# A change to a kernel

A Trainium2 kernel in raw Bass. Each change is traced through the code before it is run; then its result is given, and at the end why.

## The inputs

From the reference program:

~~~python
kernel_name = 'mk_flamingo_gated_d2_seqx_r4_4aa9a5'
~~~

The reference program's inputs, by name, type and shape:

~~~text
x: float32 [16, 256, 256]
ctx_768: float32 [16, 256, 192]
mask_BxS2_bk0: bool [16, 256]
g_xattn: float32 [2]
g_ffn: float32 [2]
L0_xattn_ln_x_g: float32 [192]
L0_xattn_ln_x_b: float32 [192]
L0_xattn_ln_l_g: float32 [256]
L0_xattn_ln_l_b: float32 [256]
L0_xattn_qn_g: float32 [64]
L0_xattn_kn_g: float32 [64]
L0_xattn_Wq: float32 [256, 256]
L0_xattn_Wkv: float32 [512, 192]
L0_xattn_Wlkv: float32 [512, 256]
L0_xattn_Wo: float32 [256, 256]
L0_xattn_bo: float32 [256]
L0_ffn_Wg: float32 [8, 256]
L0_ffn_W1: float32 [8, 352, 256]
L0_ffn_W2: float32 [8, 352, 256]
L0_ffn_W3: float32 [8, 256, 352]
L0_ffn_Ws1: float32 [352, 256]
L0_ffn_Ws2: float32 [352, 256]
L0_ffn_Ws3: float32 [256, 352]
L1_xattn_Wq: float32 [256, 256]
L1_xattn_bq: float32 [256]
L1_xattn_Wk: float32 [192, 256]
L1_xattn_bk: float32 [256]
L1_xattn_Wv: float32 [192, 256]
L1_xattn_bv: float32 [256]
L1_ffn_w_red: float32 [256, 16]
L1_ffn_wg: float32 [8, 16]
L1_ffn_W1: float32 [8, 256, 512]
L1_ffn_b1: float32 [8, 512]
L1_ffn_W2: float32 [8, 512, 256]
L1_ffn_b2: float32 [8, 256]
~~~

## The kernel

This version passes the check below. Parts that the changes do not touch are left out, as marked.

~~~python
import itertools
import numpy as np
import concourse.bass as bass
from concourse import mybir
from contextlib import ExitStack
F32 = mybir.dt.float32
F16 = mybir.dt.float16
I32 = mybir.dt.int32
U8 = mybir.dt.uint8
ALU = mybir.AluOpType
ACT = mybir.ActivationFunctionType
AX = mybir.AxisListType
ds = bass.ds
P = 128
B, S, C = 16, 256, 256
# ... lines 16 to 19 left out
NT = B * T
NTOK = B * S
E = 8
CTX_CHUNKS = [(0, P), (P, DC - P)]
F0 = 352
F0_CHUNKS = [(0, P), (P, P), (2 * P, F0 - 2 * P)]
F1 = 512
F1P = F1 + 16
REG = NTOK + P
SHARED = E * REG
DUMMY0 = SHARED + NTOK
DUMMY1 = E * REG
WSCALE = 64.0
ROUTED0 = 2 * NT + E - 1
ROUTED1 = NT + E - 1
# ... lines 35 to 41 stand in the diff
    def __init__(self, eng, sem, base=0):
        self.eng, self.sem, self.base, self.n = eng, sem, base, 0
    def link(self, ins):
        self.mark(ins)
        self.wait()
    def mark(self, ins):
        self.n += 1
        ins.then_inc(self.sem, 1)
    def wait(self):
        self.eng.wait_ge(self.sem, self.base + self.n)
def phase_semaphore(nc, g, name):
    g["semaphores"].append(nc.alloc_semaphore(name=name))
    return g["semaphores"][-1]
def end_of_phase(nc, g):
    nc.clear_and_free_semaphores(g["semaphores"])
    nc.all_engine_barrier()
    g["semaphores"] = []
def program(nc, a, out):
    root = ExitStack()
    with root:
        def sb(name, shape, dt=F32, ctx=root):
            return ctx.enter_context(nc.sbuf_tensor(name, shape, dt))
        def sem(name, ctx=root):
            return ctx.enter_context(nc.semaphore(name))
        def dram(name, shape, dt=F32):
            return nc.dram_tensor(name, shape, dt, kind="Internal").ap()
# ... lines 68 to 70 left out
        g["z1"] = dram("z1_rows", (DUMMY1 + E * P, W1))
# ... lines 72 to 89 left out
        g["padding"] = sb("padding_rows", [P, W1])
        with ExitStack() as l1:
# ... lines 92 to 101 left out
            g["b1"], g["b2"] = right("b1_rows", [P, E * F1]), right("b2_rows", [P, E * C])
            phase_layer1(nc, a, g, out)
            end_of_phase(nc, g)
def on_left(nc, ctx):
    return lambda name, shape, dt=F32: ctx.enter_context(nc.sbuf_tensor(name, shape, dt))
def on_right(nc, ctx):
    return lambda name, shape, dt=F32: ctx.enter_context(nc.sbuf_tensor(name, shape, dt, side="right"))
def phase_constants(nc, a, g):
    with ExitStack() as c:
# ... lines 111 to 113 left out
        with nc.Block() as block:
# ... lines 115 to 123 left out
            def _(v):
# ... lines 125 to 127 left out
                v.memset(g["padding"][:], 0.0)
# ... lines 129 to 131 left out
                v.memset(g["padding"][:, NUMBER:NUMBER + 1], float(NTOK))
# ... lines 133 to 147 left out
class Weights:
# ... lines 149 to 159 left out
    def pieces(self, j, q):
        expert = j - q
        yield self.stage1[q][:, :], P, self.F, self.high1, self.low1, q * self.EW * self.F + expert * (self.F // 2)
        for _, rows, chunk, place in self.second[q]:
            yield self.stage2[q][0:rows, place * C:(place + 1) * C], rows, C, self.high2, self.low2, chunk * self.EW * C + expert * (C // 2)
    def load(self, sp, j, q):
        sp.wait_ge(self.low_done, count(j - 1))
        sp.dma_start(self.stage1[q][:], self.first_rows[ds(j * P, P), :]).then_inc(self.landed[q], 16)
        for row, rows, _, place in self.second[q]:
            sp.dma_start(self.stage2[q][0:rows, place * C:(place + 1) * C],
                         self.second_rows[ds((j - q) * (F0 // 2) + row, rows), :]).then_inc(self.landed[q], 16)
    def high(self, act, j, q):
# ... lines 172 to 174 left out
        for stage, rows, width, high, _, at in self.pieces(j, q):
            ins = act.activation(high[0:rows, ds(at, width)], stage, ACT.Copy, scale=WSCALE)
        ins.then_inc(self.high_done, 1)
    def low(self, v, j, q):
        v.wait_ge(self.high_done, j + 1)
        for stage, rows, width, high, low, at in self.pieces(j, q):
            ins = v.scalar_tensor_tensor(low[0:rows, ds(at, width)], stage, WSCALE, high[0:rows, ds(at, width)], ALU.mult, ALU.subtract)
        ins.then_inc(self.low_done, 1)
class NextWeights:
# ... lines 184 to 196 left out
    def load(self, eng, i, q):
        if not isinstance(i, int) or i >= 4:
            eng.wait_ge(self.low_done, i - 2)
            eng.sem_inc(self.g["carried_a"], 1)
        if q < 2:
            rows = self.first_rows[ds((i - q) * (P // 4), P), q * C:(q + 1) * C]
        else:
            rows = self.second_rows[ds((i - q) * (P // 2) + (q - 2) * P, P), :]
        eng.dma_start(self.stage[q][:], rows).then_inc(self.landed[q], 16)
    def high(self, act, i, q):
# ... lines 207 to 209 left out
        act.activation(high[:, ds(at, C)], self.stage[q][:], ACT.Copy, scale=WSCALE).then_inc(self.high_done, 1)
    def low(self, v, i, q):
        high, low, at = self.place(i, q)
        v.wait_ge(self.high_done, i + 1)
        v.scalar_tensor_tensor(low[:, ds(at, C)], self.stage[q][:], WSCALE, high[:, ds(at, C)], ALU.mult, ALU.subtract).then_inc(self.low_done, 1)
# ... lines 215 to 218 left out
def over_batches(eng, first, step, last=B - 3, peeled=4, stop=B + 2):
# ... lines 220 to 222 left out
    with eng.Fori(peeled, end - 1, 2) as n:
# ... lines 224 to 227 left out
class Route:
    def __init__(self, nc, g, take, tag, K, SL, PR, RUN, rows, wg):
        self.nc, self.g, self.K, self.SL, self.PR, self.RUN, self.rows, self.wg = nc, g, K, SL, PR, RUN, rows, wg
        sb = lambda n, s, d=F32: take(f"{tag}_{n}", s, d)
# ... lines 232 to 249 left out
        self.zrow = [sb(f"z_halves{p}", [P, T, rows.shape[1]]) for p in range(2)]
# ... lines 251 to 258 left out
        if K == 1:
            self.number = sb("token_numbers", [P, T])
# ... lines 261 to 277 left out
    def pool_rstd(self, pool, n):
        ch = Chain(pool, self.pool_step, n * 2)
        pool.wait_ge(self.stats_ready, n + 1)
        ch.link(pool.tensor_tensor(self.rstd[:], self.mv[:, :, 1], self.g["epst"][:, 0:T], ALU.add))
# ... lines 282 to 301 left out
    def act_z_high(self, act, n, p, shared):
# ... lines 303 to 306 left out
        for t in range(T):
            ins = act.activation(self.zhalf[p][t][:, 0:C], self.z[:, t, :], ACT.Copy)
# ... lines 309 to 320 left out
    def act_cols(self, act, n, bank):
        act.wait_ge(self.logits_ready, count(n))
        act.wait_ge(self.z_turned, n + 1)
        act.activation(self.zT[:], bank, ACT.Copy).then_inc(self.cols_ready, 1)
# ... lines 325 to 341 left out
    def vector_choose(self, v, n, p, logits, beside=None):
# ... lines 343 to 353 left out
        for k in range(self.K):
# ... lines 355 to 359 left out
            if k == 0 and self.K == 2:
                link(v.scalar_tensor_tensor(self.work[:], self.oh[0][:], -BIG, self.L[:], ALU.mult, ALU.add))
                src = self.work
        if self.K == 2:
            ch.link(v.tensor_tensor(self.A[:], self.oh[0][:], self.oh[1][:], ALU.add))
# ... lines 365 to 372 left out
    def vector_slots(self, v, n, p, prefix, beside=None):
# ... lines 374 to 382 left out
        link(v.tensor_reduce(self.sum[:], self.ex[:, :, 0:E], AX.X, ALU.add))
        link(v.reciprocal(self.sum[:], self.sum[:]))
        if self.K == 1:
            v.wait_ge(self.z_high, n + 1)
            ch.mark(v.tensor_scalar(self.zrow[p][:, :, SCALE], self.sum[:], self.g["gate"][:, 3:4], 1.0 / WSCALE, ALU.mult, ALU.mult))
            ch.mark(v.tensor_copy(self.zrow[p][:, :, NUMBER], self.number[:]))
            ch.mark(v.tensor_scalar(self.number[:], self.number[:], float(S), None, ALU.add))
        else:
            ch.mark(v.tensor_copy(self.PR[:, ds(n * T, T), 0], self.sum[:]))
            ch.mark(v.tensor_tensor(self.PR[:, ds(n * T, T), 1], self.sum[:], self.ex[:, :, E], ALU.mult))
        v.wait_ge(self.prefix_ready, n + 1)
        link(v.tensor_tensor(self.pos[:], prefix[:, 0:T, :], self.RUN[:].unsqueeze(1).to_broadcast([P, T, E]), ALU.add))
        ch.mark(v.tensor_tensor(self.RUN[:], self.RUN[:], prefix[:, T, :], ALU.add))
        for k in range(self.K):
# ... lines 397 to 399 left out
            link(v.tensor_reduce(self.slf[:, :, k], self.eq[:], AX.X, ALU.add))
        if self.K == 2:
            ch.mark(v.tensor_copy(self.SL[:, ds(n * T, T), :], self.slf[:]))
# ... lines 403 to 405 left out
    def act_tokens(self, act, n, p):
# ... lines 407 to 409 left out
        act.activation(self.zrow[p][:, :, TOKEN:TOKEN + C], self.g["XR"][:, ds(n * T, T), :], ACT.Copy).then_inc(self.tokens_copied, 1)
    def pool_scatter(self, pool, n, p):
# ... lines 412 to 416 left out
        for k in range(self.K):
            for t in range(T):
                pool.indirect_dma_start(self.rows, bass.IndirectOffsetOnAxis(ap=self.idx[p][:, k, t:t + 1], axis=0),
                                        self.zrow[p][:, t, :], None).then_inc(self.scattered[p], 16)
    def finish(self, eng, shared):
        for p in range(2):
            eng.wait_ge(self.scattered[p], (B // 2) * self.K * T * 16)
            if shared:
                eng.wait_ge(self.stored[p], (B // 2) * 16)
class Table:
    def __init__(self, nc, g, layer, space, name, tiles=None, at=0, full=False, rest_of=None):
        self.g, self.layer, self.at, self.full = g, layer, at, full
        self.RUN, self.routed, self.dummy, self.rows = ((g["RUN0"], ROUTED0, DUMMY0, g["z0"]), (g["RUN1"], tiles, DUMMY1, g["z1"]))[layer]
        self.tiles = tiles = TILES0 if layer == 0 else tiles
        self.layer0 = 1 - layer
# ... lines 432 to 435 left out
        def take(*shape, dt=F32):
            size = int(np.prod(shape))
            z = next(z for z, (x, at) in enumerate(left) if at + size <= x.shape[1])
# ... lines 439 to 441 left out
            return x.rearrange("p (a b) -> p a b", b=shape[-1]) if len(shape) == 2 else x
        self.after, self.part, self.more = take(self.routed, E1), take(self.routed, E1), take(E, NT)
        self.tiota, self.tf, self.jiota, self.jf = take(tiles, dt=I32), take(tiles), take(NT, dt=I32), take(NT)
        self.cnt, self.scan, self.before, self.base, self.steps = take(E), take(E1), take(E1), take(E1), take(E1)
# ... lines 446 to 448 left out
        self.iotas, self.numbered, self.step, self.run_ready, self.padded, self.ready = (sem(x) for x in ("iotas", "numbered", "step", "run_ready", "padded", "ready"))
# ... lines 450 to 461 left out
    def vector_link(self, v, i):
        RUN, g, tiles, routed, E1 = self.RUN, self.g, self.tiles, self.routed, self.E1
        tf, jf, cnt, more, scan, before, base, steps = self.tf, self.jf, self.cnt, self.more, self.scan, self.before, self.base, self.steps
        after, part, row, ex = self.after, self.part, self.row, self.ex
# ... lines 466 to 472 left out
        if i == 0:
            if self.full:
                ch.mark(v.scalar_tensor_tensor(cnt, RUN[:], float(1 - P), self.start, ALU.add, ALU.subtract))
# ... lines 476 to 482 left out
        elif i == 2:
            ch.mark(v.tensor_reduce(before[:, 1:E1], more, AX.X, ALU.add))
        elif i == 3:
            ch.mark(tt(scan[:, 1:E1], before[:, 1:E1], before[:, 0:E], ALU.add))
        elif i == 4:
            ch.mark(tt(before[:, 2:E1], scan[:, 2:E1], scan[:, 0:E - 1], ALU.add))
        elif i == 5:
            ch.mark(tt(before[:, 5:E1], before[:, 5:E1], before[:, 1:5], ALU.add))
        elif i == 6:
            ch.mark(v.scalar_tensor_tensor(base, before, -float(P), base, ALU.mult, ALU.add))
# ... lines 493 to 499 left out
        elif i == 8:
            ch.mark(tt(after, tf[:, 0:routed].unsqueeze(2).to_broadcast(full), before.unsqueeze(1).to_broadcast(full), ALU.is_ge))
            if self.full:
                ch.mark(tt(self.next_start, self.next_start, self.start, ALU.add))
        elif i == 9:
            ch.mark(tt(part, after, steps.unsqueeze(1).to_broadcast(full), ALU.mult))
            ch.mark(v.tensor_reduce(ex[:, first:tiles], after[:, :, 1 - self.layer0:E], AX.X, ALU.add))
        elif i == 10:
            ch.mark(v.tensor_reduce(row[:, first:tiles], part, AX.X, ALU.add))
        elif i == 11:
            ch.mark(v.scalar_tensor_tensor(row[:, first:tiles], tf[:, 0:routed], float(P), row[:, first:tiles], ALU.mult, ALU.add))
            if self.layer == 0:
                ch.mark(v.tensor_scalar(row[:, 0:first], tf[:, 0:first], float(P), float(SHARED), ALU.mult, ALU.add))
                ch.mark(v.memset(ex[:, 0:first], 0.0))
                ch.mark(v.tensor_scalar(g["base_steps"][:, 0:1], steps[:, 0:1], float(-P * first), None, ALU.add))
                ch.mark(v.tensor_copy(g["base_steps"][:, 1:E], steps[:, 1:E]))
        elif i == 12:
            ch.mark(v.tensor_copy(g["tabrow"][:, self.at:self.at + tiles], row[0:1, :]))
            ch.mark(v.tensor_copy(g["tabexp"][:, self.at:self.at + tiles], ex[0:1, :]))
        else:
            v.sem_inc(self.ready, 1)
    def vector_table(self, v, beside=lambda i: None):
        for i in range(self.LINKS):
# ... lines 523 to 532 stand in the diff
    NS1 = DC - P
    with ExitStack() as c:
        attention = ExitStack()
        attention_right = on_right(nc, attention)
        sb = lambda n, s, d=F32: attention_right(f"a0_{n}", s, d)
        pb = lambda n: c.enter_context(nc.psum_tensor(f"a0_{n}", [P, 512], F32))
        sem = lambda n: phase_semaphore(nc, g, f"a0_{n}")
        halves = lambda n, shape: [sb(f"{n}_{x}", shape, F16) for x in ("high", "low")]
        wg, bo, gate64 = sb("wg", [P, KC, E]), sb("bo", [P, C]), sb("gate_over_64", [P, 1])
        rs, on = sb("o_rsum", [P, T, H]), sb("o_norm", [P, T, C])
        wos, onTs = halves("wo", [P, KC, C]), halves("o_cols", [P, KC, S])
        rt = Route(nc, g, attention_right, "r0", 2, g["SL0"], g["PR0"], g["RUN0"], g["z0"], wg)
        weights, dummies_padded = Weights(nc, g, a, attention_right), sem("dummies_padded")
        pm = [sb(f"probs{i}", [P, 4, S]) for i in range(2)]
        va = [sb(f"v_ones{p}", [P, 4, H, D + 1]) for p in range(2)]
        qTs = [halves(f"q_cols{p}", [P, 2, S]) for p in range(2)]
# ... lines 549 to 577 left out
        with ExitStack() as early:
            table = Table(nc, g, 0, [on_right(nc, early)("table_space", [P, 2560])[:]], "t0")
# ... lines 580 to 607 left out
        with nc.Block() as block:
            @block.sync
            def _(sp):
                def load(m, p):
                    sp.wait_ge(landed[p], count((m - p) * 16))
                    sp.dma_start(g["XR"][:, ds(m * T, T), :], a["x"][ds(m * S, S), :].rearrange("(t p) c -> p t c", p=P)).then_inc(landed[p], 16)
                    sp.wait_ge(s1_norm, count(m - 1))
                    sp.dma_start(cin[p][:], a["ctx"][ds(m * S, S), :].rearrange("(t p) c -> p t c", p=P)).then_inc(landed[p], 16)
                def store(m, p):
                    sp.wait_ge(rt.z_low, m + 1)
                    sp.dma_start(g["z0"][ds(m * S + SHARED, S), :].rearrange("(t p) c -> p t c", p=P), rt.zrow[p][:]).then_inc(rt.stored[p], 16)
# ... lines 619 to 631 left out
                def tile_step(s, q, filling):
                    ex.sp_step(sp, s, q)
                def shared_tile(s):
                    m = (s + 3) // T
                    sp.wait_ge(rt.stored[m % 2], 16 * (m // 2 + 1))
                    tile_step(s, s % 4, True)
# ... lines 638 to 643 left out
                table.pad(sp, range(E))
                table.finish(sp)
                rt.finish(sp, True)
                sp.wait_ge(dummies_padded, 16 * E)
                sp.wait_ge(table.ready, 1)
                over_tiles(sp, tile_step, TILES0, None, next_weights, HEAD)
                ex.sp_finish(sp)
            @block.gpsimd
            def _(pool):
                def rstd(m):
                    ch = Chain(pool, p1, m * P1)
                    pool.wait_ge(s1_stats, m + 1)
                    ch.link(pool.tensor_tensor(r1[:], mv[:, :, 1], g["epst"][:], ALU.add))
# ... lines 657 to 659 left out
                    ch.link(pool.tensor_tensor(r2[:], r2[:], g["epst"][:, 0:T], ALU.add))
# ... lines 661 to 677 left out
                def step(n, q):
# ... lines 679 to 688 left out
                    if isinstance(n, int) and n == B:
                        pool.wait_ge(pv, 8 * B)
                        table.pool_iotas(pool)
# ... lines 692 to 697 left out
            def _(act):
                act.wait_ge(consts_in, n_consts)
                for w, halved in split:
                    act.activation(halved[0], w, ACT.Copy, scale=WSCALE).then_inc(w_high, 1)
                act.activation(wcs[0][NS1:P, 1, :], wc[0:NS1, 1, :], ACT.Copy, scale=WSCALE).then_inc(w_high, 1)
                def front_lat_cols(m):
                    act.wait_ge(v_done, count(m))
                    act.wait_ge(s1_turned, 2 * m + 1)
                    for k in range(KC):
                        ins = act.activation(lT[:, k, :], RB[0][:, k * S:(k + 1) * S], ACT.Identity, bias=lnb[:, k:k + 1], scale=lng[:, k:k + 1])
                    ins.then_inc(s1_cols, 1)
                def front_ctx_cols(m):
                    act.wait_ge(s1_turned, 2 * m + 2)
                    for k, (o, w) in enumerate(CTX_CHUNKS):
                        ins = act.activation(cT[0:w, k, :], RB[1][0:w, k * S:(k + 1) * S], ACT.Identity, bias=cnb[0:w, k:k + 1], scale=cng[0:w, k:k + 1])
                    ins.then_inc(s1_cols, 1)
                def front_lat_high(m):
                    act.wait_ge(s1_cols, 2 * m + 1)
                    act.activation(lTs[0][:], lT[:], ACT.Copy).then_inc(s1_high, 1)
                def front_ctx_high(m):
                    act.wait_ge(s1_cols, 2 * m + 2)
                    for k, (o, w) in enumerate(CTX_CHUNKS):
                        ins = act.activation(cTs[0][0:w, k, :], cT[0:w, k, :], ACT.Copy)
                    ins.then_inc(s1_high, 1)
                def front_q_tokens(m):
                    act.wait_ge(s1_qn, count(m))
                    act.wait_ge(proj_ready, 4 * m + 1)
                    act.activation(qs[:].rearrange("p h d -> p (h d)"), RB[0][:], ACT.Copy, scale=1.0 / WSCALE).then_inc(freed_act, 1)
                def front_k(m, p, i):
# ... lines 727 to 730 left out
                    act.activation(kT[:, i, :], RB[1 - i][:], ACT.Copy, scale=1.0 / WSCALE)
                    act.activation(kTs[p][0][:, i, :], RB[1 - i][:], ACT.Copy, scale=1.0 / WSCALE).then_inc(freed_act, 1)
                def front_q(m, p):
                    act.wait_ge(s1_qturned, m + 1)
                    act.activation(qTs[p][0][:].rearrange("p k s -> p (k s)"), RB[1][:], ACT.Copy, scale=gqk[:, 0:1]).then_inc(s1_qT, 1)
                def exps_of(m, p, i):
# ... lines 737 to 742 left out
                    for x in range(2):
                        h = 2 * pair + x
                        b = maskf[:, ds(m, 1), jt] if jt < 2 else bias[:, 0:1]
                        act.activation(pm[x][:, jt, :], SC[x][:, 0:S], ACT.Exp, bias=b,
                                       scale=rr[p][:, jt * 4 + h:jt * 4 + h + 1]).then_inc(exps, 1)
                def tail_cols(m):
                    act.wait_ge(s2_wo, count(m))
                    act.wait_ge(s2_turned, m + 1)
                    act.activation(onTs[0][:].rearrange("p k s -> p (k s)"), TA[:], ACT.Copy).then_inc(s2_cols, 1)
# ... lines 752 to 796 left out
                def tile_step(s, q, filling):
                    ex.act_step(act, None, s, q, filling)
                def tile(s):
                    tile_step(s, s % 4, True)
# ... lines 801 to 814 left out
                over_tiles(act, tile_step, TILES0, None, next_weights, HEAD)
            @block.vector
            def _(v):
# ... lines 818 to 821 left out
                def constants():
# ... lines 823 to 832 left out
                    ch.link(v.tensor_scalar(maskf[:], maskf[:], BIG, -BIG, ALU.mult, ALU.add))
                    ch.link(v.tensor_scalar(maskf[:], maskf[:], bias[:, 0:1], None, ALU.add))
# ... lines 835 to 884 left out
                def front_squares(m, p):
# ... lines 886 to 889 left out
                    ch.link(v.tensor_reduce(ss[:, 0:8], sq[:], AX.X, ALU.add))
# ... lines 891 to 920 left out
                def tail_x1(m):
                    ch = chains["tail"]
                    xr = g["XR"][:, ds(m * T, T), :]
                    v.wait_ge(s2_wo, m + 1)
                    ch.link(v.scalar_tensor_tensor(xr, TB[:].rearrange("p (t c) -> p t c", t=T), gate64[:, 0:1], xr, ALU.mult, ALU.add))
                    v.sem_inc(s2_read, 1)
                    ch.link(v.tensor_tensor(xr, xr, bo[:].unsqueeze(1).to_broadcast([P, T, C]), ALU.add))
# ... lines 928 to 988 left out
                def slots_to_results():
# ... lines 990 to 995 left out
                    ch.link(v.tensor_reduce(less[:], sel[:], AX.X, ALU.add))
                    ch.link(v.tensor_tensor(SL, slf[:], less[:], ALU.subtract))
                def tile_step(s, q, filling):
                    if isinstance(s, int) and s == TILES0:
                        slots_to_results()
                    ex.vector_step(v, None, s, q, filling)
                def tile(s):
                    tile_step(s, s % 4, True)
# ... lines 1004 to 1033 left out
                table.vector_numbers(v)
# ... lines 1035 to 1037 left out
                table.vector_table(v, beside_table)
                tile(11)
                over_tiles(v, tile_step, TILES0, None, next_weights, HEAD)
            @block.tensor
            def _(pe):
# ... lines 1043 to 1216 left out
                def tile_step(s, q, filling):
                    ex.pe_step(pe, experts, s, q)
                run = tile_runner(tile_step, experts)
# ... lines 1220 to 1242 left out
                pe.wait_ge(table.ready, 1)
                over_tiles(pe, tile_step, TILES0, experts, next_weights, HEAD)
class XRTile:
    def __init__(self, xr, n):
        self.xr, self.n = xr, n
    def __getitem__(self, k):
        _, t, _ = k
        return self.xr[:, ds(self.n * T + t, 1), :].rearrange("p o c -> p (o c)")
def pad_dummies(sp, g, rows, dummy, done):
    for d in range(E):
        sp.dma_start(rows[dummy + d * P:dummy + (d + 1) * P, :], g["padding"][:, 0:rows.shape[1]]).then_inc(done, 16)
class TileExperts:
    def __init__(self, eng, name, table, n, top, shared):
        self.eng, self.table, self.n, self.top, self.shared = eng, table, n, top, shared
        self.register = [eng.alloc_register(f"{name}{z}") for z in range(4)]
        self.looping, self.loaded = False, {}
    def at(self, i):
        return self.table[0:1, ds(i, 1)]
    def enter_loop(self, s):
        self.looping = True
        for i in (s - 2, s - 1, s):
            self.eng.reg_load(self.register[i % 4], self.at(i))
    def leave_loop(self):
        self.looping, self.loaded = False, {}
    def of(self, k):
# ... lines 1268 to 1272 left out
        if i not in self.loaded:
            self.loaded[i] = self.eng.value_load(self.at(i), min_val=0, max_val=self.top)
        return self.loaded[i]
    def ahead(self):
        if self.looping:
            self.eng.reg_load(self.register[(self.q + 1) % 4], self.at(self.s + 1))
# ... lines 1279 to 1286 left out
def over_tiles(eng, step, n, experts=None, next_weights=None, at=-3, loop=8):
# ... lines 1288 to 1293 left out
    for first, end, filling in loops:
# ... lines 1295 to 1298 left out
        with eng.Fori(first, end - 3, 4) as s:
# ... lines 1300 to 1306 left out
class Experts:
    def __init__(self, nc, g, take, layer, out, firsts, turned, results, next_weights):
        self.g, self.layer, self.out, self.next_weights = g, layer, out, next_weights
        if layer == 0:
            self.tiles, self.F, self.zd, self.yd, self.EW = TILES0, F0, g["z0"], g["y0"], E + 1
            self.first_weights, self.second_weights, self.NF = (g["w13h"], g["w13l"]), (g["w2h"], g["w2l"]), 2
            self.chunks = F0_CHUNKS
        else:
            self.tiles, self.F, self.zd, self.yd, self.EW = ROUTED1, F1, g["z1"], None, E
            self.first_weights, self.second_weights, self.NF = (g["v1h"], g["v1l"]), (g["v2h"], g["v2l"]), 1
            self.chunks = [(k * P, P) for k in range(F1 // P)]
        self.NCH = len(self.chunks)
        self.HW = self.NCH * P
        self.rows = self.zd.shape[0]
        sb = lambda n, s, d=F32: take(f"e{layer}_{n}", s, d)
        sem = lambda n: phase_semaphore(nc, g, f"e{layer}_{n}")
        F, NCH = self.F, self.NCH
        self.NZ = NZ = 4
        self.NY = NY = 2 if layer == 0 else 4
        self.zT = [sb(f"z_cols{p}", [P, 2 * KC, P], F16) for p in range(NZ)]
        self.xh, self.xl = [z[:, 0:KC, :] for z in self.zT], [z[:, KC:2 * KC, :] for z in self.zT]
        self.act_out = sb("act_out", [P, F])
        self.hs = [sb(f"hidden{p}", [P, F]) for p in range(2)]
        self.hh = [sb(f"hidden_high{p}", [P, NCH, P], F16) for p in range(2)]
        self.hl = [sb(f"hidden_low{p}", [P, NCH, P], F16) for p in range(2)]
# ... lines 1332 to 1338 stand in the diff
            self.biased = sem("biased")
        self.GU, self.HT, self.Y = firsts, turned, results
        self.NH = len(turned)
        self.landed, self.stored = [sem(f"landed{p}") for p in range(NZ)], [sem(f"stored{p}") for p in range(NY)]
        self.first_done, self.act_done, self.hidden_done = (sem(x) for x in ("first_done", "act_done", "hidden_done"))
        self.h_turned, self.hhigh, self.hlow, self.y_done, self.y_out = (sem(x) for x in ("h_turned", "hhigh", "hlow", "y_done", "y_out"))
    def next_piece(self, s, ahead, filling):
        return self.layer == 0 and filling and within(s - NextWeights.FIRST + ahead, NextWeights.PIECES)
    def experts_on(self, eng):
        return TileExperts(eng, f"expert{self.layer}_", self.g["tabexp"], self.tiles, self.EW - 1, NT if self.layer == 0 else 0)
    def sp_step(self, sp, s, q):
        i, p = s + 3, (q + 3) % self.NZ
        if within(i, self.tiles):
            if self.layer == 0 and isinstance(i, int) and i < NT:
                r = SHARED + i * P
            else:
                r = sp.value_load(self.g["tabrow"][0:1, ds(i, 1)], min_val=0, max_val=self.rows - P)
            sp.wait_ge(self.first_done, count(i - self.NZ + 1))
            sp.dma_start_transpose(self.zT[p][:], self.zd[ds(r, P), 0:C].bitcast(F16)).then_inc(self.landed[p], 16)
    def sp_finish(self, sp):
        for p in range(self.NY):
            sp.wait_ge(self.stored[p], 16 * len(range(p, self.tiles, self.NY)))
    def pool_step(self, pool, s, q):
# ... lines 1362 to 1368 stand in the diff
            pool.sem_inc(self.g["carried"], 1)
            pool.indirect_dma_start(self.out, bass.IndirectOffsetOnAxis(ap=self.number[p][:], axis=0), self.ys[p][:], None,
                                    bounds_check=NTOK - 1, oob_is_err=False).then_inc(self.stored[p], 16)
    def pe_step(self, pe, experts, s, q):
        layer, NF, F, EW, NCH, NH, C_ = self.layer, self.NF, self.F, self.EW, self.NCH, self.NH, C
        (wh, wl), (uh, ul) = self.first_weights, self.second_weights
        xh, xl = self.xh, self.xl
        i, p, z = s, q % 2, q % self.NZ
        if within(i, self.tiles):
            e = experts.of(0)
            pe.wait_ge(self.hidden_done, count(i - 1))
            pe.wait_ge(self.landed[z], (i - z) * (16 // self.NZ) + 16)
            for k in range(KC):
                for x, w in ((xh, wh), (xh, wl), (xl, wh)):
                    for f in range(NF):
                        off = e * (NF * F) + (k * EW * NF * F + f * F) if layer == 0 else e * (KC * F1P) + k * F1P
                        ins = pe.matmul(self.GU[p][f][:, 0:F], x[z][:, k, :], w[:, ds(off, F)],
# ... lines 1386 to 1396 left out
        if within(i, self.tiles):
            e = experts.of(-2)
            pe.wait_ge(self.y_out, count(i - (0 if layer == 0 else 1)))
            pe.wait_ge(self.hlow, i + 1)
            for n, (o, m) in enumerate(self.chunks):
                off = e * C + n * EW * C if layer == 0 else e * (NCH * C) + n * C
                for x, w in ((self.hh, uh), (self.hh, ul), (self.hl, uh)):
                    ins = pe.matmul(self.Y[p], x[p][0:m, n, :], w[0:m, ds(off, C)],
                                    start=(n == 0 and x is self.hh and w is uh), stop=(n == NCH - 1 and x is self.hl))
            ins.then_inc(self.y_done, 1)
    def act_step(self, act, experts, s, q, filling):
        layer, F, g = self.layer, self.F, self.g
        i, p = s - 3, (q + 1) % 2
        if within(i, self.tiles) and layer == 0:
            act.wait_ge(self.y_out, i + 1)
            act.sem_inc(g["carried_a"], 1)
            act.dma_start(self.yd[ds(i * P, P), :], self.ys[p][:]).then_inc(self.stored[p], 16)
        if self.next_piece(s, NextWeights.AHEAD, filling):
            self.next_weights.load(act, s - NextWeights.FIRST + NextWeights.AHEAD, (q + NextWeights.AHEAD) % 4)
        i, p = s, q % self.NZ
        if within(i, self.tiles) and layer == 1:
# ... lines 1418 to 1424 stand in the diff
        if within(i, self.tiles) and layer == 1:
# ... lines 1426 to 1432 stand in the diff
                act.wait_ge(self.hidden_done, count(i))
                act.wait_ge(self.first_done, i + 1)
                act.activation(self.act_out[:], self.GU[p][0][:, 0:F], ACT.Silu, scale=1.0 / WSCALE).then_inc(self.act_done, 1)
            else:
                act.wait_ge(self.h_turned, count(i - 1))
                act.wait_ge(self.biased, i + 1)
                act.activation(self.hs[p][:], self.act_out[:], ACT.Gelu).then_inc(self.hidden_done, 1)
        i, p = s - 1, (q + 1) % 2
        if within(i, self.tiles):
            act.wait_ge(self.y_done, count(i - 1))
            act.wait_ge(self.h_turned, i + 1)
            act.activation(self.hh[p][:].rearrange("p k s -> p (k s)"), self.HT[p % self.NH][:, 0:self.HW], ACT.Copy).then_inc(self.hhigh, 1)
        i, p = s - 2, q % 2
        if within(i, self.tiles) and layer == 0:
            act.wait_ge(self.stored[p], count((i - p) * 8))
            act.wait_ge(self.y_done, i + 1)
            act.activation(self.ys[p][:], self.Y[p], ACT.Copy, scale=1.0 / WSCALE).then_inc(self.y_out, 1)
        if self.next_piece(s, 0, filling):
            self.next_weights.high(act, s - NextWeights.FIRST, q)
    def vector_step(self, v, experts, s, q, filling):
        layer, F, g = self.layer, self.F, self.g
        i, p = s, q % 2
        if within(i, self.tiles) and layer == 1:
            e = experts.of(0)
            v.wait_ge(self.hidden_done, count(i))
            v.wait_ge(self.first_done, i + 1)
            v.scalar_tensor_tensor(self.act_out[:], self.GU[p][0][:, 0:F], 1.0 / WSCALE, g["b1"][:, ds(e * F, F)], ALU.mult, ALU.add).then_inc(self.biased, 1)
        if layer == 1:
            experts.ahead()
        i, y = s - 3, (q - 3) % self.NY
        if within(i, self.tiles) and layer == 1:
# ... lines 1464 to 1472 stand in the diff
            v.wait_ge(self.act_done, i + 1)
            v.scalar_tensor_tensor(self.hs[p][:], self.GU[p][1][:, 0:F], 1.0 / WSCALE, self.act_out[:], ALU.mult, ALU.mult).then_inc(self.hidden_done, 1)
        i, p = s - 1, (q + 1) % 2
        if within(i, self.tiles):
            v.wait_ge(self.y_done, count(i - 1))
            v.wait_ge(self.hhigh, i + 1)
            v.tensor_tensor(self.hl[p][:].rearrange("p k s -> p (k s)"), self.HT[p % self.NH][:, 0:self.HW],
                            self.hh[p][:].rearrange("p k s -> p (k s)"), ALU.subtract).then_inc(self.hlow, 1)
        if self.next_piece(s, 0, filling):
            self.next_weights.low(v, s - NextWeights.FIRST, q)
def gather(pool, idx, k, t, rows, dst, done):
    pool.indirect_dma_start(dst, None, rows, bass.IndirectOffsetOnAxis(ap=idx[:, k, t:t + 1], axis=0)).then_inc(done, 16)
def phase_layer1(nc, a, g, out):
    with ExitStack() as c:
        sb = lambda n, s, d=F32: c.enter_context(nc.sbuf_tensor(f"a1_{n}", s, d))
# ... lines 1488 to 1511 left out
        full_table = Table(nc, g, 1, [sb("full_table_space", [P, 1024])[:]], "t1_full", tiles=EARLY1, full=True)
        table = Table(nc, g, 1, [sb("table_space", [P, 1280])[:]], "t1", tiles=ROUTED1 - EARLY1, at=EARLY1, rest_of=full_table)
# ... lines 1514 to 1535 left out
        biases = [(g["b1"][:], a["b1"].rearrange("(o e) f -> o (e f)", o=1).to_broadcast([P, E * F1])),
                  (g["b2"][:], a["b2"].rearrange("(o e) f -> o (e f)", o=1).to_broadcast([P, E * C]))]
        n_consts = 16 * len(loads)
        def full_rows_written(eng):
            for p in range(2):
                eng.wait_ge(rt.scattered[p], len(range(p, FULL_FROM + 1, 2)) * T * 16)
        with nc.Block() as block:
            @block.sync
            def _(sp):
                def load_y(m, p):
                    sp.wait_ge(s1_x2, count(m - 1))
                    sp.dma_start(ysh[p][:], g["y0"][ds(m * S, S), :].rearrange("(t p) c -> p t c", p=P)).then_inc(landed_y[p], 16)
                def load_ctx(m, p):
                    sp.wait_ge(s1_turned, count(m - 1))
                    sp.dma_start(cin[p][:], a["ctx"][ds(m * S, S), :].rearrange("(t p) c -> p t c", p=P)).then_inc(landed_c[p], 16)
                def step(n, q):
                    if within(n + 4, B):
                        load_y(n + 4, q)
                    if isinstance(n, int) and n == -4:
                        for dst, src in loads:
                            sp.dma_start(dst, src).then_inc(consts_in, 16)
                    if isinstance(n, int) and n == 2:
                        pad_dummies(sp, g, g["z1"], DUMMY1, dummies_padded)
                    if isinstance(n, int) and n == 0:
                        for dst, src in biases:
                            sp.dma_start(dst, src).then_inc(biases_in, 16)
                    if within(n + 3, B):
                        load_ctx(n + 3, 1 - q)
                over_batches(sp, -4, step, B - 5, stop=B)
                def tile_step(s, q, filling):
                    ex.sp_step(sp, s, q)
# ... lines 1567 to 1576 stand in the diff
                sp.wait_ge(dummies_padded, 16 * E)
                sp.wait_ge(table.ready, 1)
                over_tiles(sp, tile_step, ROUTED1, None, None, EARLY1 - 3, EARLY1)
                ex.sp_finish(sp)
            @block.gpsimd
            def _(pool):
                pool.iota(numbers[:], pattern=[[P, T]], base=0, channel_multiplier=1).then_inc(numbered, 1)
                def fetch(n, p):
                    pool.wait_ge(slots_ready, n + 1)
                    pool.sem_inc(g["carried"], 1)
                    for k in range(2):
                        for t in range(T):
                            gather(pool, idx[p], k, t, g["y0"], yk[p][:, k, t, :], gathered[p])
                def rstd(m):
                    ch = Chain(pool, p1, m * P1)
                    pool.wait_ge(s1_stats, m + 1)
                    ch.link(pool.tensor_tensor(r1[:], mv[:, :, 1], g["epst"][:, 0:T], ALU.add))
# ... lines 1594 to 1596 left out
                def step(n, q):
# ... lines 1598 to 1606 left out
                    if isinstance(n, int) and n == FULL_FROM + 1:
                        full_table.pool_iotas(pool)
                        table.pool_iotas(pool)
# ... lines 1610 to 1614 left out
                def tile_step(s, q, filling):
                    ex.pool_step(pool, s, q)
                def tile(s):
                    tile_step(s, s % 4, False)
# ... lines 1619 to 1630 left out
                over_tiles(pool, tile_step, ROUTED1, None, None, 6, EARLY1)
            @block.scalar
            def _(act):
                act.wait_ge(consts_in, n_consts)
                def joint_weights():
                    act.wait_ge(joined, 1)
                    act.activation(wqk[:].rearrange("p k d -> p (k d)"), WB[:, 0:KC * (DC + 1)], ACT.Copy).then_inc(joint_ready, 1)
                    act.wait_ge(joined, 2)
                    for k, (o, w) in enumerate(D_CHUNKS):
                        ins = act.activation(bqk[0:w, k:k + 1], PJ[0:w, k:k + 1], ACT.Copy)
                    ins.then_inc(joint_ready, 1)
                def columns(m, p):
# ... lines 1643 to 1645 left out
                    act.activation(lT[:].rearrange("p k s -> p (k s)"), BT[:], ACT.Copy)
                    for k, (o, w) in enumerate(CTX_CHUNKS):
                        ins = act.activation(cT[p][0:w, k, :], BC[0:w, k * S:(k + 1) * S], ACT.Copy)
# ... lines 1649 to 1655 left out
                def copy_v(m, p):
                    act.wait_ge(pv, count(m - 1))
                    act.wait_ge(proj_ready, 2 * m + 2)
                    act.activation(vt[p][:].rearrange("p t c -> p (t c)"), BT[:], ACT.Copy).then_inc(v_tokens, 1)
# ... lines 1660 to 1665 left out
                def prob_columns(n):
                    act.wait_ge(pv, count(n))
                    act.wait_ge(p_turned, n + 1)
                    act.activation(pT[:].rearrange("p j s -> p (j s)"), PT[:], ACT.Copy).then_inc(p_cols, 1)
# ... lines 1670 to 1691 left out
                tile_step = lambda s, q, filling: ex.act_step(act, experts, s, q, filling)
                run = tile_runner(tile_step, experts)
# ... lines 1694 to 1698 left out
                rt.act_exp(act, last - 2)
                full_rows_written(act)
                act.wait_ge(full_table.ready, 1)
                tile(0)
                tile(1)
                rt.act_cols(act, last - 1, z_bank)
                rt.act_z_high(act, last - 1, 0, False)
                rt.act_tokens(act, last - 1, 0)
                tile(2)
                tile(3)
                rt.act_exp(act, last - 1)
                rt.act_cols(act, last, z_bank)
                rt.act_z_high(act, last, 1, False)
                rt.act_tokens(act, last, 1)
                tile(4)
# ... lines 1714 to 1721 stand in the diff
            def _(v):
                for x in cT:
                    v.memset(x[ONES:ONES + 1, 1, :], 1.0).then_inc(ones_ready, 1)
                chains = {}
                def router_norms():
                    v.wait_ge(numbered, 1)
                    v.tensor_copy(rt.number[:], numbers[:])
                    v.wait_ge(consts_in, n_consts)
                    ch = Chain(v, cstep)
                    ch.link(v.tensor_tensor(wsq[:], wg1[:], wg1[:], ALU.mult))
                    ch.link(v.tensor_reduce(wnorm[:], wsq[:], AX.X, ALU.add))
                    ch.link(v.tensor_scalar(wnorm[:], wnorm[:], 1e-8, None, ALU.max))
                    v.sem_inc(wg_norms, 1)
                    return ch
                def router_joint(ch):
# ... lines 1737 to 1750 left out
                def slots(m, p):
                    v.wait_ge(gathered[p], count((m - p) * 32))
                    v.tensor_copy(pr[p][:], g["PR0"][:, ds(m * T, T), :])
                    v.tensor_copy(idx[p][:].rearrange("p k t -> p t k"), g["SL0"][:, ds(m * T, T), :]).then_inc(slots_ready, 1)
                def x2_step(m, p, i):
                    xr = g["XR"][:, ds(m * T, T), :]
# ... lines 1757 to 1763 left out
                    if i < 4:
                        ch.mark(v.scalar_tensor_tensor(ysh[p][:, t, :], yk[p][:, k, t, :], pr[p][:, t, k:k + 1], ysh[p][:, t, :], ALU.mult, ALU.add))
                    elif i == 4:
                        ch.mark(v.scalar_tensor_tensor(xr, ysh[p][:], g["gate"][:, 2:3], xr, ALU.mult, ALU.add))
# ... lines 1768 to 1795 left out
                def x3(m):
# ... lines 1797 to 1800 left out
                    for t in range(T):
                        ch.mark(v.scalar_tensor_tensor(xr[:, t, :], O[:, t * C:(t + 1) * C], rs[:, t:t + 1], xr[:, t, :], ALU.mult, ALU.add))
# ... lines 1803 to 1805 left out
                def step(n, q):
# ... lines 1807 to 1828 left out
                    if isinstance(n, int) and n == FULL_FROM + 3:
                        for i in range(12, Table.LINKS):
                            full_table.vector_link(v, i)
                        table.vector_numbers(v)
# ... lines 1833 to 1845 left out
                def beside_early(i):
                    if i == 3:
                        v.wait_ge(biases_in, 32)
                        v.tensor_scalar(g["b2"][:], g["b2"][:], WSCALE, None, ALU.mult).then_inc(ex.scaled, 1)
# ... lines 1850 to 1875 left out
                table.vector_table(v, beside_table)
                for s in range(10, HEAD1):
                    tile(s)
                over_tiles(v, lambda s, q, filling: ex.vector_step(v, experts, s, q, filling), ROUTED1, experts, None, HEAD1, EARLY1)
            @block.tensor
            def _(pe):
# ... lines 1882 to 1976 left out
                tile_step = lambda s, q, filling: ex.pe_step(pe, experts, s, q)
                run = tile_runner(tile_step, experts)
# ... lines 1979 to 2006 left out
                pe.wait_ge(table.ready, 1)
                over_tiles(pe, tile_step, ROUTED1, experts, None, HEAD1, EARLY1)
def lay_out(inputs):
    i = {k: np.asarray(v) for k, v in inputs.items()}
    def columns(*vectors):
        return np.concatenate([np.pad(x, (0, -len(x) % P)).reshape(-1, P) for x in vectors]).T
    T_ = lambda x: np.ascontiguousarray(np.swapaxes(x, -1, -2))
    return {
# ... lines 2015 to 2029 left out
        "v1": i["L1_ffn_W1"], "b1": i["L1_ffn_b1"], "v2": i["L1_ffn_W2"], "b2": i["L1_ffn_b2"],
    }
def kernel(**inputs):
# ... lines 2033 to 2036 left out
    for name, array in lay_out(inputs).items():
        array = np.ascontiguousarray(array)
        arrays[f"in_{name}"] = array
        args[name] = nc.dram_tensor(f"in_{name}", array.shape, mybir.dt.from_np(array.dtype), kind="ExternalInput").ap()
# ... lines 2041 to 2044 left out
~~~

## The check

Each version is built for the chip and then run in the instruction-level simulator with its race detector on. The run must end, and the outputs must be finite and agree with the reference within bounds. A version can fail by a data race, a semaphore race, a deadlock, NaN or inf, wrong values, a read of memory that it has not written, or a refusal by the build. The simulator fills memory that was never written with NaN and refuses most reads of bytes that still belong to an earlier tile. The race detector takes semaphore waits and drains, with what follows from them, as order. Queue order serves between TensorE's matmuls and transposes, except in the row-tile case below; on another engine it does not order a compute instruction's write after an earlier compute instruction's read, whatever the distance. It also counts as data races, when nothing orders them, two engines on one PSUM bank and 32-partition quadrant, reads included; two matmuls from different row tiles of one tiling mode into one bank and quadrant; and two Pool instructions in which different Q7 cores both read or both write the same 16 partitions, the cores being counted from each operand's start partition. A wait on an engine's compute instruction covers its earlier compute instructions. Most reads of SBUF or PSUM bytes last written under another tensor's name are refused, padding included.

## Change 1, to the kernel above

~~~diff
--- before.py
+++ after.py
@@ -35,7 +35,7 @@
 TILES0 = ROUTED0 + NT
 HEAD = 12
 EARLY1, HEAD1, FULL_FROM = 16, 15, B - 5
-TOKEN, NUMBER, SCALE, W1 = C, 2 * C, 2 * C + 1, 2 * C + 2
+NUMBER, SCALE, TOKEN, W1 = C, C + 1, C + 2, 2 * C + 2
 EPS = 1e-5
 BIG = 1e30
 class Chain:
@@ -523,10 +523,11 @@
             self.vector_link(v, i)
             beside(i)
     def pad(self, eng, experts):
+        width = C if self.layer == 0 else TOKEN
         eng.wait_ge(self.run_ready, 1)
         for e in experts:
             r = eng.value_load(self.runi[0:1, e:e + 1], min_val=e * REG, max_val=e * REG + NTOK)
-            eng.dma_start(self.rows[ds(r, P), :], self.g["padding"][:, 0:self.rows.shape[1]]).then_inc(self.padded, 16)
+            eng.dma_start(self.rows[ds(r, P), 0:width], self.g["padding"][:, 0:width]).then_inc(self.padded, 16)
     def finish(self, eng):
         eng.wait_ge(self.padded, 16 * E)
 def phase_layer0(nc, a, g, l1):
@@ -1332,7 +1333,7 @@
         self.ys = [sb(f"y_rows{p}", [P, C]) for p in range(NY)]
         if layer == 1:
             self.offset_ready, self.b2_scaled, self.scaled = sem("offset_ready"), sem("b2_scaled"), sem("scaled")
-            self.tokens = [sb(f"token_rows{p}", [P, W1 - TOKEN]) for p in range(NZ)]
+            self.tokens = [sb(f"token_rows{p}", [P, W1 - NUMBER]) for p in range(NZ)]
             self.yb = [sb(f"y_offset{p}", [P, C]) for p in range(NY)]
             self.number = [sb(f"token_numbers{p}", [P, 1], I32) for p in range(NY)]
             self.tokens_landed = [sem(f"tokens_landed{p}") for p in range(NZ)]
@@ -1362,7 +1363,7 @@
         i, y = s - 1, (q - 1) % self.NY
         if within(i, self.tiles):
             pool.wait_ge(self.b2_scaled, i + 1)
-            pool.tensor_tensor(self.yb[y][:], self.yb[y][:], self.tokens[y][:, 0:C], ALU.add).then_inc(self.offset_ready, 1)
+            pool.tensor_tensor(self.yb[y][:], self.yb[y][:], self.tokens[y][:, TOKEN - NUMBER:W1 - NUMBER], ALU.add).then_inc(self.offset_ready, 1)
         i, p = s - 3, (q - 3) % self.NY
         if within(i, self.tiles):
             pool.wait_ge(self.y_out, i + 1)
@@ -1418,7 +1419,7 @@
             r = act.value_load(g["tabrow"][0:1, ds(i, 1)], min_val=0, max_val=self.rows - P)
             act.wait_ge(self.y_out, count(i - self.NZ + 1))
             act.sem_inc(g["carried_a"], 1)
-            act.dma_start(self.tokens[p][:], self.zd[ds(r, P), TOKEN:W1]).then_inc(self.tokens_landed[p], 16)
+            act.dma_start(self.tokens[p][:], self.zd[ds(r, P), NUMBER:W1]).then_inc(self.tokens_landed[p], 16)
         if layer == 1:
             experts.ahead()
         i, y = s - 1, (q - 1) % self.NY
@@ -1426,7 +1427,7 @@
             e = experts.of(-1)
             act.wait_ge(self.y_out, count(i - self.NY + 1))
             act.wait_ge(self.tokens_landed[y], (i - y) * (16 // self.NZ) + 16)
-            act.activation(self.yb[y][:], g["b2"][:, ds(e * C, C)], ACT.Copy, scale=self.tokens[y][:, SCALE - TOKEN:SCALE - TOKEN + 1]).then_inc(self.b2_scaled, 1)
+            act.activation(self.yb[y][:], g["b2"][:, ds(e * C, C)], ACT.Copy, scale=self.tokens[y][:, SCALE - NUMBER:SCALE - NUMBER + 1]).then_inc(self.b2_scaled, 1)
         i, p = s, q % 2
         if within(i, self.tiles):
             if layer == 0:
@@ -1464,9 +1465,9 @@
             token = self.tokens[y]
             v.wait_ge(self.stored[y], count((i - y) * (16 // self.NY)))
             v.wait_ge(self.offset_ready, i + 1)
-            v.tensor_copy(self.number[y][:], token[:, NUMBER - TOKEN:NUMBER - TOKEN + 1])
+            v.tensor_copy(self.number[y][:], token[:, 0:1])
             v.wait_ge(self.y_done, i + 1)
-            v.scalar_tensor_tensor(self.ys[y][:], self.Y[(q + 1) % 2], token[:, SCALE - TOKEN:SCALE - TOKEN + 1], self.yb[y][:], ALU.mult, ALU.add).then_inc(self.y_out, 1)
+            v.scalar_tensor_tensor(self.ys[y][:], self.Y[(q + 1) % 2], token[:, SCALE - NUMBER:SCALE - NUMBER + 1], self.yb[y][:], ALU.mult, ALU.add).then_inc(self.y_out, 1)
         i, p = s, q % 2
         if within(i, self.tiles) and layer == 0:
             v.wait_ge(self.h_turned, count(i - 1))
@@ -1567,10 +1568,7 @@
                 sp.wait_ge(s1_turned, B)
                 full_rows_written(sp)
                 sp.wait_ge(full_table.ready, 1)
-                for s in range(-3, 8):
-                    tile_step(s, s % 4, False)
-                table.pad(sp, range(E))
-                for s in range(8, EARLY1 - 3):
+                for s in range(-3, EARLY1 - 3):
                     tile_step(s, s % 4, False)
                 table.finish(sp)
                 rt.finish(sp, False)
@@ -1714,8 +1712,11 @@
                 tile(5)
                 tile(6)
                 rt.act_exp(act, last)
+                PADDING = {s: range(2 * (s - 8), 2 * (s - 7)) for s in range(8, 8 + E // 2)}
                 for s in range(7, HEAD1):
                     tile(s)
+                    if s in PADDING:
+                        table.pad(act, PADDING[s])
                 act.wait_ge(table.ready, 1)
                 over_tiles(act, tile_step, ROUTED1, experts, None, HEAD1, EARLY1)
             @block.vector
~~~

### Trace

**Step 1. The diff in order.**
- Constants: `NUMBER, SCALE, TOKEN, W1 = C, C + 1, C + 2, 2 * C + 2`, that is 256, 257, 258, 514. Before they were 512, 513, 256 (TOKEN) and 514. The z1 row width is unchanged.
- `Table.pad`: a new `width`, 256 for layer 0 and 258 for layer 1. Both DMA sides are cut to `0:width`.
- `self.tokens`: width `W1 - NUMBER` = 258, as before (514 − 256).
- `pool_step`: reads token columns 2:258 instead of 0:256.
- `act_step`: the DMA source is now `NUMBER:W1`, columns 256:514 of z1. The scale column goes from 257 to 1.
- `vector_step`: the number comes from column 0 and the scale from column 1.
- SP of layer 1: `table.pad(sp, range(E))` is removed and the two loops are joined into `range(-3, 13)`.
- ACT of layer 1: `PADDING` maps s = 8..11 to expert pairs, with `table.pad(act, ...)` after each such tile.

**Step 2. Do the row's writers agree with the new offsets?** For a routed row, `act_tokens` writes `TOKEN:TOKEN + C` = 258:514. `vector_slots` writes column `SCALE` = 257 and column `NUMBER` = 256. The z halves occupy the first 256 fp32 columns, as read by `self.zd[ds(r, P), 0:C].bitcast(F16)`. The ranges 0:256, 256, 257 and 258:514 tile the 514 columns without overlap. `pool_scatter` sends the whole `zrow[p][:, t, :]`, so a routed row arrives complete.

**Step 3. Readers of `tokens`.** DRAM columns 256:514 land in SBUF columns 0:258. The number is therefore at 0, the scale at `SCALE - NUMBER` = 1 and the token at 2:258. `pool_step` takes `TOKEN - NUMBER:W1 - NUMBER` = 2:258, which is 256 wide and matches `yb`. The fp32 start at column 2 is byte 8 of the tile, a multiple of 4, so it meets the element-alignment rule that the Trainium skill gives under "SBUF — State Buffer". The shapes agree.

**Step 4. The padding source.** `v.memset(g["padding"][:], 0.0)` fills the tile and `v.memset(g["padding"][:, NUMBER:NUMBER + 1], float(NTOK))` puts 4096 in column 256. The cut source `0:258` holds z zeros, number 4096 and scale 0. For layer 0, `width = C` reaches columns 0:256, the only columns that `sp_step` reads from z0.

**Step 5. Does every padding row's byte that is read still get written?** For layer 1 expert e with n routed tokens, r = e * 4224 + n. Routed rows lie below r, and `pad` covers r to r + 127. Formerly it wrote columns 0:514 of those rows; now it writes `self.rows[ds(r, P), 0:width]`, columns 0:258. Columns 258:514 lose that write.

Other printed writers of z1 are these:
- `pool_scatter` writes rows at positions taken from RUN, one per token, hence below r.
- `pad_dummies` writes `rows[dummy + d * P:...]` from `DUMMY1 = E * REG` = 33792 upward, beyond every region. It still writes full width.

No printed line writes columns 258:514 of rows r to r + 127. `g["z1"]` is an Internal DRAM tensor, created by `dram("z1_rows", ...)`, with no initial contents.

**Step 6. Is that part read?** A partial tile of expert e starts at `e * REG + 128 * k` and reads 128 rows. With n = 500, for example, its last tile takes rows 384 to 511, and rows 500 to 511 are padding. ACT does `act.dma_start(self.tokens[p][:], self.zd[ds(r, P), NUMBER:W1])`, all 128 rows and columns 256:514. Columns 258:514 of rows 500 to 511 are read although never written.

The first 16 tiles come from `full_table`, which counts only full tiles through `float(1 - P)`, so they escape. The remaining `ROUTED1 - EARLY1` = 39 − 16 = 23 tiles, with NT = 32, include each expert's partial tile. A run without a partial tile would need all eight counts to be multiples of 128.

**Step 7. Can the unwritten bytes be harmless because padding rows are dropped?** The number 4096 exceeds `bounds_check=NTOK - 1`, so `indirect_dma_start` drops those rows and the output is not reached. The values travel on before that, however. Pool adds `tokens[y][:, 2:258]` into `yb`, and the vector engine adds `yb` to `Y * scale`, with scale 0, into `ys`. A zero scale does not remove an added NaN. The check forbids both the read of unwritten memory and NaN on the way. The DMA read precedes Pool's addition, so the unwritten read is met first.

**Step 8. The moved pads.** `PADDING` gives 8:(0,1), 9:(2,3), 10:(4,5), 11:(6,7). All eight experts are covered once and `range(7, 15)` visits all four keys. `padded` still reaches 16 * 8 = 128, which SP's `table.finish(sp)` awaits. Every pad waits `run_ready` ≥ 1; a repeated wait on a standing value passes.

Could SP block ACT? SP now reaches `table.finish(sp)` after s = 12, having issued loads up to tile 15. ACT tiles 8 to 11 need tiles no later than 11, already issued by then, so this wait closes no cycle.

Could the vector engine block it? ACT stops after tile 8 for `run_ready`, while vector tile 9 needs `hhigh` 9 from ACT tile 9. The place of the `run_ready` increment among the vector tiles is left out, so nothing is concluded.

**Step 9. ACT's reads of padded rows.** ACT's token loads of tile 16 onward need the pads to have landed. The Trainium skill says under "DMA: Bandwidth & Descriptors" that DMAs from one engine do not complete in issue order. Whether ACT's printed waits (`table.ready`, `y_out`, `tokens_landed`) order the pads and scatters before that load is not traced here. The pads still raise the same `padded` semaphore, which SP's `table.finish(sp)` awaits. This stays an open point, weaker than step 6.

**Step 10. Weighing.** The offsets agree and the pad count is whole. The certain fault is the token part of padding rows, which is read by the `tokens` load and no longer written. It occurs on any schedule with a partial tile. The forecast is a failure through reading never-written DRAM, with NaN in `yb` as its direct consequence if the DMA itself is let through.

Verdict before the run: it reads memory that it has not written, or goes out of bounds (chance of passing: 8 in 100).

### Result

The version produced NaN or inf.

~~~text
NonfiniteError: z1_rows has 20224 nan elements, 61.240310077519375%
~~~

## Trying a fix

Steps 5 and 6 found it. The named z1_rows read is 128 × 258 = 33024 elements; 20224 = 79 × 256, or 61.24%: 79 padding rows lack exactly columns 258:514. Layer 1's pad must write them again, since Pool adds them all; its `width` is the faulty line.

~~~diff
--- before.py
+++ after.py
@@ -524,5 +524,5 @@
             beside(i)
     def pad(self, eng, experts):
-        width = C if self.layer == 0 else TOKEN
+        width = C if self.layer == 0 else W1
         eng.wait_ge(self.run_ready, 1)
         for e in experts:
~~~

The pad again covers all 514 columns, and `padding` holds zeros there except 4096 at column 256, so the tokens load is finite. The new column order and the pads on ACT stay, and `padded` still reaches 128. The failing read had finite number and scale columns, so its pad had landed and the tiles did not deadlock before it. What remains is step 9's open order between pads and ACT's token loads. Chance of passing: 85 in 100.

The patched version passed the check.

The run confirms that writing all 514 columns of layer 1's padding rows clears the failure, with the pads still on ACT; the patched version was not run on a chip. The patch cures the fault and adds no wait. It gives up the narrower pad in layer 1, while the new column order and the moved pads stay. The pass names no line that orders the pads before ACT's token loads.

## Why change 1 failed

The deciding rule comes from the check: memory never written holds NaN, and NaN on the way fails. The passing kernel was protected by `self.rows[ds(r, P), :]`, which wrote every column of a padding row. By the code only the checker objects: on a chip the stale values would stay in their own partitions, and the scatter drops those rows by `bounds_check=NTOK - 1`. This is not run on a chip.

The trace in hindsight. The forecast was right in its cause, and steps 5 and 6 decided it. The report comes as NaN in `z1_rows`, at the very load that step 7 named, rather than as a refused read. A load that meets padding rows comes after all the pads in ACT's program, so the deadlock left open in step 8 did not strike even in the failing run. The patched version keeps the pads on ACT and passed with the race detector on, so neither that deadlock nor the race left open in step 9 showed in the check.

To carry over. When a change narrows the write that fills padding rows, compare its columns with every later load of those rows, including columns whose results are discarded.
